# A change to a kernel

A Trainium2 kernel in Tile for eight cores. Each change is traced through the code before it is run; then its result is given, and at the end why.

## The inputs

From the reference program:

~~~python
kernel_name = 'mk_xattn_ffn_d2_seqx_r2_599342'
~~~

The reference program's inputs, by name, type and shape, before any split over the cores:

~~~text
x: bfloat16 [8, 100, 512]
ctx_1024: bfloat16 [8, 722, 512]
L0_xattn_w_q: bfloat16 [512, 512]
L0_xattn_w_k: bfloat16 [512, 512]
L0_xattn_w_v: bfloat16 [512, 512]
L0_xattn_w_o: bfloat16 [512, 512]
L0_ffn_gate_w: bfloat16 [8, 512]
L0_ffn_balance_bias: bfloat16 [8]
L0_ffn_w1: bfloat16 [8, 1024, 512]
L0_ffn_w2: bfloat16 [8, 512, 1024]
L1_xattn_Wq: bfloat16 [512, 512]
L1_xattn_bq: bfloat16 [512]
L1_xattn_Wk: bfloat16 [512, 512]
L1_xattn_bk: bfloat16 [512]
L1_xattn_Wv: bfloat16 [512, 512]
L1_xattn_bv: bfloat16 [512]
L1_xattn_Wo: bfloat16 [512, 512]
L1_xattn_bo: bfloat16 [512]
L1_ffn_Wg: bfloat16 [8, 512]
L1_ffn_ln_scale: bfloat16 [8, 512]
L1_ffn_ln_bias: bfloat16 [8, 512]
L1_ffn_W1: bfloat16 [8, 512, 128]
L1_ffn_b1: bfloat16 [8, 128]
L1_ffn_W2: bfloat16 [8, 128, 512]
L1_ffn_b2: bfloat16 [8, 512]
~~~

## The kernel

This version passes the check below.

~~~python
from concourse import mybir, bass
from concourse.masks import make_identity
BF = mybir.dt.bfloat16
F32 = mybir.dt.float32
U32 = mybir.dt.uint32
AF = mybir.ActivationFunctionType
OP = mybir.AluOpType
AX = mybir.AxisListType
ET = mybir.EngineType
CORES = ("core_a", "core_b", "hbm")
T = 100
D = 512
NK = 722
NKP = 768
KL = NK - 640
HK = 361
NH = 16
E = 8
GROUPS = [list(range(8))]
SCALE = 1.0 / (32.0 ** 0.5)
SHIFT = 32.0
SUM_LO, SUM_HI = 1e-28, 1e34
def input_shard_spec():
    return {
        "x": (CORES, None, None),
        "ctx_1024": (CORES, None, None),
        "L0_ffn_w1": (CORES, None, None),
        "L0_ffn_w2": (CORES, None, None),
    }
def kernel(tc, ins, outs):
    nc = tc.nc
    with tc.sbuf_pool(name="sb", bufs=1) as sb, \
         tc.sbuf_pool(name="rot", bufs=2) as rot, \
         tc.psum_pool(name="ps", bufs=1) as ps, \
         tc.manual_schedule(engines={ET.PE, ET.Activation, ET.DVE, ET.Pool}):
        body(tc, nc, ins, outs, sb, rot, ps)
def body(tc, nc, ins, outs, sb, rot, ps):
    def one(shape=(128, 512), dt=F32):
        return ps.tile(list(shape), dt, name="one", tag="one", bufs=3)
    def two():
        return ps.tile([128, 2, 512], F32, name="two", tag="two", bufs=2)
    turn_no = [0]
    def flat():
        turn_no[0] += 1
        return two()[:, 0, :] if turn_no[0] % 5 in (2, 4) else one()[:]
    def load_t(src, rows, name, eng=nc.sync):
        t = sb.tile([128, src.shape[-1] // 128, rows], BF, name=name)
        eng.dma_start_transpose(out=t[:], in_=src)
        return t
    ctx = ins["ctx_1024"]
    CA = 368
    ctxT = sb.tile([128, 4, NKP], BF, name="ctxT")
    nc.sync.dma_start_transpose(out=ctxT[:, :, 0:CA], in_=ctx[0, 0:CA, :])
    wk, wq = ins["L0_xattn_w_k"], ins["L0_xattn_w_q"]
    wk0 = [load_t(wk[0:256, :], 256, "wk00")]
    xb = sb.tile([T, D], BF, name="xb")
    nc.scalar.dma_start(out=xb[:], in_=ins["x"][0])
    ct2 = sb.tile([2, D], BF, name="ct2")
    nc.scalar.dma_start(out=ct2[:], in_=ctx[0, 720:722, :])
    nc.sync.dma_start_transpose(out=ctxT[:, :, CA:720], in_=ctx[0, CA:720, :])
    wq0 = [load_t(wq[0:256, :], 256, "wq00")]
    wk0.append(load_t(wk[256:512, :], 256, "wk01"))
    wq0.append(load_t(wq[256:512, :], 256, "wq01"))
    wv0 = load_t(ins["L0_xattn_w_v"][:, :], 512, "wv0")
    wo0 = load_t(ins["L0_xattn_w_o"][:, :], 512, "wo0")
    wv1 = load_t(ins["L1_xattn_Wv"][:, :], 512, "wv1")
    w1T = load_t(ins["L0_ffn_w1"][0], 1024, "w1T")
    w2T = load_t(ins["L0_ffn_w2"][0], 512, "w2T")
    wk1 = load_t(ins["L1_xattn_Wk"][:, :], 512, "wk1")
    wq1 = load_t(ins["L1_xattn_Wq"][:, :], 512, "wq1")
    wo1 = load_t(ins["L1_xattn_Wo"][:, :], 512, "wo1")
    W1f = sb.tile([128, E, 4, 128], BF, name="W1f")
    W2f = sb.tile([128, E, D], BF, name="W2f")
    nc.scalar.preload_act_table_set("natural_log_exp_and_others")
    ident = sb.tile([128, 128], BF, name="ident")
    make_identity(nc, ident[:])
    ones = sb.tile([128, 512], BF, name="ones")
    nc.vector.memset(ones[:], 1.0)
    nc.vector.memset(ctxT[:, :, NK:NKP], 0.0)
    pts = [sb.tile([128, 12, 128], BF, name=f"pt{i}") for i in range(6)]
    for t in pts:
        nc.vector.memset(t[:, :, T:128], 0.0)
    small = sb.tile([32, D], BF, name="small")
    for i, nm in enumerate(("L0_ffn_gate_w", "L1_ffn_Wg", "L1_ffn_ln_scale", "L1_ffn_ln_bias")):
        nc.gpsimd.dma_start(out=small[8 * i:8 * i + 8, :], in_=ins[nm][:, :])
    small2 = sb.tile([20, 128], BF, name="small2")
    for i, nm in enumerate(("L1_xattn_bq", "L1_xattn_bk", "L1_xattn_bv")):
        nc.gpsimd.dma_start(out=small2[4 * i:4 * i + 4, :], in_=ins[nm][:].rearrange("(a b) -> a b", b=128))
    nc.gpsimd.dma_start(out=small2[12:20, :], in_=ins["L1_ffn_b1"][:, :])
    k0, k1 = [sb.tile([128, 4, NKP], BF, name=n) for n in ("k0", "k1")]
    v0, v1 = [sb.tile([128, 6, NH, 33], BF, name=n) for n in ("v0", "v1")]
    oTs = [sb.tile([128, 4, 128], BF, name=f"oT{i}") for i in range(2)]
    for o in oTs:
        nc.gpsimd.memset(o[:, :, T:128], 0.0)
    for k in (k0, k1):
        nc.gpsimd.memset(k[:, :, NK:NKP], 0.0)
    for v in (v0, v1):
        nc.gpsimd.memset(v[:, :, :, 32:33], 1.0)
    bo_all = sb.tile([T, D], BF, name="bo_all")
    nc.gpsimd.dma_start(out=bo_all[:], in_=ins["L1_xattn_bo"][:].rearrange("(a b) -> a b", a=1).to_broadcast([T, D]))
    b2 = sb.tile([8, D], BF, name="b2")
    nc.gpsimd.dma_start(out=b2[:], in_=ins["L1_ffn_b2"][:, :])
    bal = sb.tile([1, E], BF, name="bal")
    nc.gpsimd.dma_start(out=bal[:], in_=ins["L0_ffn_balance_bias"][:].rearrange("(a b) -> a b", a=1))
    iota8 = sb.tile([T, E], F32, name="iota8")
    nc.gpsimd.iota(iota8[:], pattern=[[1, E]], base=0, channel_multiplier=0, allow_small_or_imprecise_dtypes=True)
    def warm(n):
        p = one()
        for i in range(n):
            nc.tensor.matmul(p[:], lhsT=ones[:, 0:128], rhs=ones[:], start=True, stop=True)
    def ln_stats(stats, mv=None, rstd=None):
        if mv is None:
            mv = rot.tile([T, 2], F32, name="bnmv")
            rstd = rot.tile([T, 1], F32, name="rstd")
        nc.vector.bn_aggr(mv[:], stats[:].rearrange("p a b -> p (a b)"))
        lv = rot.tile([T, 1], F32, name="bnlv")
        nc.scalar.activation(lv[:], mv[:, 1:2], AF.Ln, bias=1e-5)
        nc.scalar.activation(rstd[:], lv[:], AF.Exp, scale=-0.5)
        return mv, rstd
    def ln_apply(src, mv, rstd, xh, parts=2):
        n = D // parts
        for c in range(parts):
            cols = slice(n * c, n * c + n)
            nc.vector.tensor_scalar(xh[:, cols], src[:, cols], mv[:, 0:1], rstd[:], op0=OP.subtract, op1=OP.mult)
    def transpose_half(xh, xT, c):
        p = one([128, 2, T], BF)
        for k in range(2):
            nc.tensor.transpose(p[:, k, :], xh[:, (2 * c + k) * 128:(2 * c + k + 1) * 128], ident[0:T, 0:T])
        nc.vector.tensor_copy(xT[:, 2 * c:2 * c + 2, :], p[:])
    def transpose_x(xh, xT, strided=False):
        if not strided:
            for c in range(2):
                transpose_half(xh, xT, c)
            return
        p = one([128, 4, T], BF)
        for k in range(4):
            nc.tensor.transpose(p[:, k, :], xh[:, bass.ds(k, 128, step=4)], ident[0:T, 0:T])
        nc.vector.tensor_copy(xT[:], p[:])
    def q_piece(q, xT, w, wo, o, n, bias):
        p = one([128, n, T])
        for i in range(n):
            for k in range(4):
                nc.tensor.matmul(p[:, i, :], lhsT=w[:, k, wo + 128 * i:wo + 128 * i + 128], rhs=xT[:, k, :],
                                 start=(k == 0), stop=(k == 3))
        if bias is None:
            nc.vector.tensor_copy(q[:, o:o + n, :], p[:])
        else:
            nc.vector.tensor_tensor(q[:, o:o + n, :], p[:], bias[:, o:o + n].unsqueeze(2).to_broadcast([128, n, T]),
                                    op=OP.add)
    def k_mm(c, w, wo, p=None, ks=range(4)):
        if p is None:
            p = one()
        for k in ks:
            nc.tensor.matmul(p[:, 0:HK], lhsT=w[:, k, wo:wo + 128], rhs=ctxT[:, k, HK * c:HK * c + HK],
                             start=(k == 0), stop=(k == 3))
        return p
    def k_ev(kT, o, c, p, bias, eng):
        dst = kT[:, o, HK * c:HK * c + HK]
        if bias is None and eng == "act":
            nc.scalar.copy(dst, p[:, 0:HK])
        elif bias is None:
            nc.vector.tensor_copy(dst, p[:, 0:HK])
        elif eng == "act":
            nc.scalar.activation(dst, p[:, 0:HK], AF.Identity, bias=bias[:, o:o + 1])
        else:
            nc.vector.tensor_scalar(dst, p[:, 0:HK], bias[:, o:o + 1], None, op0=OP.add)
    def k_piece(kT, o, w, wo, bias, eng):
        for c in range(2):
            k_ev(kT, o, c, k_mm(c, w, wo), bias, eng)
    def v_mm(i, w, p=None, ks=range(4)):
        if p is None:
            p = one()
        for k in ks:
            nc.tensor.matmul(p[:], lhsT=ctxT[:, k, 128 * i:128 * i + 128], rhs=w[:, k, :], start=(k == 0),
                             stop=(k == 3))
        return p
    def v_ev(v, i, p, eng):
        dst = v[:, i, :, 0:32]
        src = p[:].rearrange("p (h d) -> p h d", d=32)
        if eng == "act":
            nc.scalar.copy(dst, src)
        else:
            nc.vector.tensor_copy(dst, src)
    class Attn:
        def __init__(self, l, qT, kT, v, w, resid, vbias, strided):
            self.l, self.qT, self.kT, self.v, self.w = l, qT, kT, v, w
            self.resid, self.vbias, self.strided = resid, vbias, strided
            self.oT = oTs[int(l)]
            self.at = sb.tile([T, NH, 32], BF, name="at" + l)
            self.rec = sb.tile([T, NH], F32, name="rec" + l)
            self.mv = sb.tile([T, 2], F32, name="mv" + l)
            self.rstd = sb.tile([T, 1], F32, name="rstd" + l)
            self.xo = sb.tile([T, D], F32, name="xo" + l)
            self.xh = sb.tile([T, D], BF, name="xh" + l)
            self.xT = sb.tile([128, 4, T], BF, name="xT" + l)
        def scores(self, p, split=()):
            g, jj = p // 2, 2 * (p % 2)
            pt = pts[p % 6]
            banks, tiles = {}, {}
            for j in range(2):
                if j in split:
                    banks[j] = [one(), one()]
                else:
                    tiles[j] = two()
                    banks[j] = [tiles[j][:, c, :] for c in range(2)]
            for i in range(6):
                for j in range(2):
                    rows = slice(32 * (jj + j), 32 * (jj + j) + 32)
                    c, s = divmod(i, 3)
                    nc.tensor.matmul(banks[j][c][:, s * T:(s + 1) * T], lhsT=self.kT[rows, g, 128 * i:128 * i + 128],
                                     rhs=self.qT[rows, g, :], start=True, stop=True)
            for j in range(2):
                if j in split:
                    for c in range(2):
                        nc.scalar.activation(pt[:, 6 * j + 3 * c:6 * j + 3 * c + 3, 0:T],
                                             banks[j][c][:, 0:3 * T].rearrange("p (s t) -> p s t", s=3), AF.Exp,
                                             bias=-SHIFT, scale=SCALE)
                else:
                    nc.scalar.activation(pt[:, 6 * j:6 * j + 6, 0:T].rearrange("p (c s) t -> p c s t", c=2),
                                         tiles[j][:, :, 0:3 * T].rearrange("p c (s t) -> p c s t", s=3), AF.Exp,
                                         bias=-SHIFT, scale=SCALE)
        SEG = ((0, 8), (8, 12), (12, 16))
        def values(self, p):
            if p == 6:
                self.acc = one([128, 4, 33])
            elif p in (0, 4):
                self.acc = ps.tile([128, 8, 33], F32, name="acc", tag="acc", bufs=1)
            base = {0: 0, 1: 0, 2: 8, 3: 12}[p // 2] if p >= 4 else 0
            for j in range(2):
                h = 2 * p + j
                for i in range(6):
                    r = KL if i == 5 else 128
                    nc.tensor.matmul(self.acc[:, h - base, :], lhsT=pts[p % 6][0:r, 6 * j + i, :],
                                     rhs=self.v[0:r, i, h, :], start=(i == 0), stop=(i == 5))
        def normalize(self, seg):
            a, b = self.SEG[seg]
            o = self.acc
            nc.vector.reciprocal(self.rec[:, a:b], o[0:T, 0:b - a, 32])
            nc.vector.tensor_tensor(self.at[:, a:b, :], o[0:T, 0:b - a, 0:32],
                                    self.rec[:, a:b].unsqueeze(2).to_broadcast([T, b - a, 32]), op=OP.mult)
        def turn(self, g, n):
            p = one([128, n, T], BF)
            flat = self.at[:].rearrange("t h d -> t (h d)")
            for i in range(n):
                nc.tensor.transpose(p[:, i, :], flat[:, (g + i) * 128:(g + i + 1) * 128], ident[0:T, 0:T])
            dst = self.oT[:, g:g + n, 0:T]
            if self.vbias is None:
                nc.vector.tensor_copy(dst, p[:])
            else:
                nc.vector.tensor_tensor(dst, p[:], self.vbias[:, g:g + n].unsqueeze(2).to_broadcast([128, n, T]),
                                        op=OP.add)
        def count(self):
            self.cb = rot.tile([T, 2, NH], BF, name="cntb")
            nc.gpsimd.tensor_scalar(self.cb[:, 0, :], self.rec[:], 1.0 / SUM_HI, None, op0=OP.is_lt)
            nc.gpsimd.tensor_scalar(self.cb[:, 1, :], self.rec[:], 1.0 / SUM_LO, None, op0=OP.is_gt)
        def flag(self):
            p = one()
            nc.tensor.matmul(p[0:1, 0:2 * NH], lhsT=ones[0:T, 0:1], rhs=self.cb[:].rearrange("t a h -> t (a h)"),
                             start=True, stop=True)
            self.fp = p
        def flag_reduce(self):
            fl = sb.tile([1, 1], mybir.dt.int32, name="flag" + self.l)
            nc.vector.tensor_reduce(out=fl[:], in_=self.fp[0:1, 0:2 * NH], axis=AX.X, op=OP.max)
            return fl
        def o_start(self):
            self.ph = [two(), two()]
            for half in range(2):
                for n, r in enumerate(self.resid):
                    nc.tensor.matmul(self.ph[half][:, 0, 0:256], lhsT=ident[0:T, :],
                                     rhs=r[:, 256 * half:256 * half + 256], start=(n == 0), stop=False)
        def o_part(self, g, half):
            cols = slice(256 * half, 256 * half + 256)
            nc.tensor.matmul(self.ph[half][:, 0, 0:256], lhsT=self.oT[:, g, :], rhs=self.w[:, g, cols],
                             start=False, stop=(g == 3))
        def o_parts(self, gs):
            for g in gs:
                for half in range(2):
                    self.o_part(g, half)
        def o_second(self, gs=(2, 3)):
            self.stats = rot.tile([T, 2, 6], F32, name="bnst")
            for half in range(2):
                cols = slice(256 * half, 256 * half + 256)
                for g in gs:
                    self.o_part(g, half)
                p = self.ph[half][0:T, 0, 0:256]
                nc.vector.bn_stats(self.stats[:, half, :], p)
                nc.scalar.copy(self.xo[:, cols], p)
        def norm_a(self):
            ln_stats(self.stats, self.mv, self.rstd)
        def norm_b(self):
            ln_apply(self.xo[:], self.mv, self.rstd, self.xh, 1 if self.strided else 2)
        def norm_c(self):
            transpose_x(self.xh, self.xT, self.strided)
        def true_max(self):
            flat = self.at[:].rearrange("t h d -> t (h d)")
            with tc.For_i(0, 4) as g:
                gs = bass.ds(g, 1)
                qg = rot.tile([128, T], BF, name="qg_fb", bufs=1)
                kg = rot.tile([128, NK], BF, name="kg_fb", bufs=1)
                vg = rot.tile([128, 6, 4, 33], BF, name="vg_fb", bufs=1)
                ag = rot.tile([T, 128], BF, name="ag_fb", bufs=1)
                nc.vector.tensor_copy(qg[:], self.qT[:, gs, :].rearrange("p a t -> p (a t)"))
                nc.vector.tensor_copy(kg[:], self.kT[:, gs, 0:NK].rearrange("p a t -> p (a t)"))
                nc.vector.tensor_copy(vg[:], self.v[:, :, bass.ds(4 * g, 4), :])
                for j in range(4):
                    rows = slice(32 * j, 32 * j + 32)
                    p = two()
                    for c in range(2):
                        nc.tensor.matmul(p[0:T, c, 0:HK], lhsT=qg[rows, :], rhs=kg[rows, HK * c:HK * c + HK],
                                         start=True, stop=True)
                    nm = rot.tile([T, 1], F32, name="nm_fb")
                    nc.vector.tensor_reduce(out=nm[:], in_=p[0:T, :, 0:HK], axis=AX.XY, op=OP.max, negate=True)
                    nc.vector.tensor_scalar(nm[:], nm[:], SCALE, None, op0=OP.mult)
                    pr = rot.tile([T, NK], BF, name="pr_fb", bufs=1)
                    sm = rot.tile([T, 1], F32, name="sm_fb")
                    nc.scalar.activation(pr[:].rearrange("p (c t) -> p c t", c=2), p[0:T, :, 0:HK], AF.Exp,
                                         bias=nm[:], scale=SCALE, accum_out=sm[:])
                    nc.vector.reciprocal(sm[:], sm[:])
                    pT = one([128, 6, T], BF)
                    for i in range(6):
                        r = KL if i == 5 else 128
                        nc.tensor.transpose(pT[0:r, i, :], pr[:, 128 * i:128 * i + r], ident[0:T, 0:T])
                    pTs = rot.tile([128, 6, T], BF, name="pTs_fb", bufs=1)
                    nc.vector.tensor_copy(pTs[:, 0:5, :], pT[:, 0:5, :])
                    nc.vector.tensor_copy(pTs[0:KL, 5, :], pT[0:KL, 5, :])
                    o = one()
                    for i in range(6):
                        r = KL if i == 5 else 128
                        nc.tensor.matmul(o[0:T, 0:32], lhsT=pTs[0:r, i, :], rhs=vg[0:r, i, j, 0:32],
                                         start=(i == 0), stop=(i == 5))
                    nc.vector.tensor_scalar(ag[:, rows], o[0:T, 0:32], sm[:], None, op0=OP.mult)
                nc.vector.tensor_copy(flat[:, bass.ds(128 * g, 128)], ag[:])
            self.turn(0, 2)
            self.turn(2, 2)
            self.o_start()
            self.o_parts((0, 1))
            self.o_second()
            self.norm_a()
        def fallback(self, fl):
            bad = nc.values_load(fl[0:1, 0:1], min_val=0, max_val=1 << 20, skip_runtime_bounds_check_because="count")
            with tc.If(bad != 0):
                self.true_max()
    warm(9)
    q0 = sb.tile([128, 4, T], BF, name="q0")
    xha = sb.tile([T, D], BF, name="xha")
    xTa = sb.tile([128, 4, T], BF, name="xTa")
    sta = rot.tile([T, 2, 6], F32, name="bnst")
    for c in range(2):
        nc.vector.bn_stats(sta[:, c, :], xb[:, 256 * c:256 * c + 256])
    mva, rsa = ln_stats(sta)
    ln_apply(xb[:], mva, rsa, xha)
    pct = one([128, 4, 2], BF)
    for k in range(4):
        nc.tensor.transpose(pct[:, k, :], ct2[:, k * 128:(k + 1) * 128], ident[0:2, 0:2])
    nc.vector.tensor_copy(ctxT[:, :, 720:722], pct[:])
    k_ev(k0, 0, 0, k_mm(0, wk0[0], 0), None, "dve")
    k_ev(k0, 1, 0, k_mm(0, wk0[0], 128), None, "act")
    transpose_x(xha, xTa)
    k_ev(k0, 0, 1, k_mm(1, wk0[0], 0), None, "dve")
    k_ev(k0, 1, 1, k_mm(1, wk0[0], 128), None, "act")
    q_piece(q0, xTa, wq0[0], 0, 0, 2, None)
    a0 = Attn("0", q0, k0, v0, wo0, [xb], None, False)
    a0.scores(0)
    k_piece(k0, 2, wk0[1], 0, None, "dve")
    a0.scores(1)
    q_piece(q0, xTa, wq0[1], 0, 2, 2, None)
    k_ev(k0, 3, 0, k_mm(0, wk0[1], 128), None, "dve")
    a0.scores(2)
    k_ev(k0, 3, 1, k_mm(1, wk0[1], 128), None, "dve")
    v_ev(v0, 0, v_mm(0, wv0), "dve")
    a0.scores(3)
    for i in (1, 2):
        v_ev(v0, i, v_mm(i, wv0), "dve")
    a0.scores(4)
    for i in (3, 4):
        v_ev(v0, i, v_mm(i, wv0), "dve")
    a0.scores(5)
    v_ev(v0, 5, v_mm(5, wv0), "dve")
    p = one([128, 4, 32], BF)
    for k in range(4):
        nc.tensor.transpose(p[:, k, :], small[:, k * 128:(k + 1) * 128], ident[0:32, 0:32])
    smT = sb.tile([128, 4, 32], BF, name="smT")
    nc.scalar.copy(smT[:], p[:])
    p = one([128, 4, 32], BF)
    for k in range(4):
        nc.tensor.transpose(p[:, k, :], small[:, bass.ds(k, 128, step=4)], ident[0:32, 0:32])
    smTs = sb.tile([128, 4, 32], BF, name="smTs")
    nc.scalar.copy(smTs[:], p[:])
    p = one([128, 32], BF)
    nc.tensor.transpose(p[:, 0:20], small2[:], ident[0:20, 0:20])
    s2T = sb.tile([128, 20], F32, name="s2T")
    nc.scalar.copy(s2T[:], p[:, 0:20])
    a0.values(0)
    a0.values(1)
    a0.scores(6)
    a0.values(2)
    a0.values(3)
    a0.normalize(0)
    v_ev(v1, 0, v_mm(0, wv1), "dve")
    a0.scores(7)
    a0.values(4)
    a0.values(5)
    a0.turn(0, 2)
    a0.normalize(1)
    a0.values(6)
    a0.values(7)
    a0.normalize(2)
    a0.count()
    a0.turn(2, 1)
    a0.o_start()
    a0.o_parts((0,))
    a0.turn(3, 1)
    a0.o_parts((1,))
    a0.flag()
    a0.o_parts((2,))
    fl0 = a0.flag_reduce()
    a0.o_second((3,))
    a0.norm_a()
    a0.fallback(fl0)
    a0.norm_b()
    v_ev(v1, 1, v_mm(1, wv1), "act")
    v_ev(v1, 2, v_mm(2, wv1), "act")
    a0.norm_c()
    x1, xT1 = a0.xo, a0.xT
    xall = sb.tile([128, E, 4 * T], BF, name="xall")
    with tc.collective(replica_groups=GROUPS, shared_outs=[xall[:]], sems=1) as cc:
        (recv,) = cc.sems
        inc = cc.remote_dma_broadcast_einops(xall[:], xT1[:].rearrange("p k t -> p (k t)"), remote_sem=recv,
                                             repeat="R p f -> S p R f")
        cc.wait_inc(recv, inc, acquire=[xall[:]])
    lg0 = sb.tile([T, E], F32, name="lg0")
    p = one()
    for k in range(4):
        nc.tensor.matmul(p[0:T, 0:E], lhsT=xT1[:, k, :], rhs=smT[:, k, 0:8], start=(k == 0), stop=False)
    nc.tensor.matmul(p[0:T, 0:E], lhsT=ones[0:1, 0:T], rhs=bal[:], start=False, stop=True)
    nc.vector.tensor_copy(lg0[:], p[0:T, 0:E])
    m8 = sb.tile([T, 8], F32, name="m8")
    i8 = sb.tile([T, 8], U32, name="i8")
    nc.vector.max_with_indices(m8[:], i8[:], lg0[:])
    ex = sb.tile([T, 2], F32, name="ex")
    nc.scalar.activation(ex[:], m8[:, 0:2], AF.Exp, scale=-1.0)
    i8f = sb.tile([T, 8], F32, name="i8f")
    nc.vector.tensor_copy(i8f[:], i8[:])
    sg = sb.tile([T, 2], F32, name="sg")
    nc.vector.tensor_scalar(sg[:], ex[:], 1.0, None, op0=OP.add)
    nc.vector.reciprocal(sg[:], sg[:])
    den = sb.tile([T, 1], F32, name="den")
    nc.vector.tensor_scalar(den[:], sg[:, 0:1], sg[:, 1:2], 1e-6, op0=OP.add, op1=OP.add)
    nc.vector.reciprocal(den[:], den[:])
    nc.vector.tensor_scalar(sg[:], sg[:], den[:], None, op0=OP.mult)
    c0 = sb.tile([T, E], F32, name="c0")
    c1 = sb.tile([T, E], F32, name="c1")
    nc.vector.tensor_scalar(c0[:], iota8[:], i8f[:, 0:1], sg[:, 0:1], op0=OP.is_equal, op1=OP.mult)
    nc.vector.tensor_scalar(c1[:], iota8[:], i8f[:, 1:2], sg[:, 1:2], op0=OP.is_equal, op1=OP.mult)
    combb = sb.tile([T, E], BF, name="combb")
    nc.vector.tensor_tensor(combb[:], c0[:], c1[:], op=OP.add)
    for i in (3, 4, 5):
        v_ev(v1, i, v_mm(i, wv1), "act")
    def spread(src, c, p):
        for e in range(4 * c, 4 * c + 4):
            nc.tensor.matmul(p[:, (e % 4) * T:(e % 4 + 1) * T], lhsT=src[:, e:e + 1].to_broadcast([T, 128]),
                             rhs=ident[0:T, 0:T], start=True, stop=True)
        return p[:, 0:4 * T].rearrange("p (e t) -> p e t", t=T)
    def acc_bank():
        return ps.tile([128, 512], F32, name="acc", tag="acc", bufs=1)
    xav = xall[:].rearrange("p r (k t) -> p r k t", k=4)
    hT = sb.tile([128, 8, 800], BF, name="hT")
    def h_piece(m):
        for c in range(2):
            p = flat()
            for k in range(4):
                nc.tensor.matmul(p[:, 0:400], lhsT=w1T[:, k, m * 128:(m + 1) * 128],
                                 rhs=xav[:, 4 * c:4 * c + 4, k, :], start=(k == 0), stop=(k == 3))
            nc.scalar.activation(hT[:, m, 400 * c:400 * c + 400], p[:, 0:400], AF.Silu)
    h_piece(0)
    nc.scalar.dma_start(out=W1f[:], in_=ins["L1_ffn_W1"].rearrange("e (p k) h -> p e k h", k=4))
    cb = sb.tile([128, E, T], BF, name="cb")
    for c in range(2):
        nc.vector.tensor_copy(cb[:, 4 * c:4 * c + 4, :], spread(combb, c, acc_bank()))
        if c == 0:
            h_piece(1)
    cball = sb.tile([128, E, T], BF, name="cball")
    with tc.collective(replica_groups=GROUPS, shared_outs=[cball[:]], sems=1) as cc:
        (recv,) = cc.sems
        inc = cc.remote_dma_broadcast_einops(cball[:], cb[:], remote_sem=recv, rearrange="R p S t -> S p R t")
        cc.wait_inc(recv, inc, acquire=[cball[:]])
    W1s = sb.tile([128, E, 4, 128], BF, name="W1s")
    lnsb = sb.tile([128, E, 4], BF, name="lnsb")
    nc.gpsimd.tensor_copy(lnsb[:], smTs[:, :, 16:24].rearrange("p k e -> p e k"))
    for e in range(E):
        nc.gpsimd.tensor_tensor(W1s[:, e], W1f[:, e], lnsb[:, e, :].unsqueeze(2).to_broadcast([128, 4, 128]),
                                op=OP.mult)
    for m in range(2, 8):
        h_piece(m)
        if m == 4:
            nc.scalar.dma_start(out=W2f[:], in_=ins["L1_ffn_W2"].rearrange("e h d -> h e d"))
    nc.scalar.preload_act_table_set("natural_log_exp_and_others")
    def split(src, l, eng=nc.vector):
        hi = sb.tile([T, D], BF, name="hi" + l)
        lo = sb.tile([T, D], BF, name="lo" + l)
        eng.tensor_copy(hi[:], src[:])
        eng.tensor_tensor(lo[:], src[:], hi[:], op=OP.subtract)
        return [hi, lo]
    x1s = split(x1, "1")
    x2 = sb.tile([T, D], F32, name="x2")
    st2 = rot.tile([T, 4, 6], F32, name="bnst2")
    def y_piece(dt, yT, slot):
        for c in range(2):
            p = flat()
            for m in range(8):
                nc.tensor.matmul(p[:, 0:400], lhsT=w2T[:, m, dt * 128:(dt + 1) * 128],
                                 rhs=hT[:, m, 400 * c:400 * c + 400], start=(m == 0), stop=(m == 7))
            nc.vector.tensor_tensor(yT[:, 4 * c:4 * c + 4, slot, :],
                                    p[:, 0:400].rearrange("p (s t) -> p s t", t=T),
                                    cball[:, 4 * c:4 * c + 4, :], op=OP.mult)
    def send_back(yT, yall):
        with tc.collective(replica_groups=GROUPS, shared_outs=[yall[:]], sems=1) as cc:
            (recv,) = cc.sems
            inc = cc.remote_dma_broadcast_einops(yall[:].rearrange("p r k t -> p r (k t)"),
                                                 yT[:].rearrange("p r k t -> p r (k t)"), remote_sem=recv,
                                                 rearrange="R p S f -> S p R f")
            cc.wait_inc(recv, inc, acquire=[yall[:]])
    def combine(yall, dts):
        p = one()
        cols = slice(dts[0] * 128, (dts[-1] + 1) * 128)
        n = 128 * len(dts)
        for i, r in enumerate(x1s):
            nc.tensor.matmul(p[0:T, 0:n], lhsT=ident[0:T, 0:T], rhs=r[:, cols], start=(i == 0), stop=False)
        for s, dt in enumerate(dts):
            for e in range(E):
                nc.tensor.matmul(p[0:T, s * 128:(s + 1) * 128], lhsT=yall[:, e, s, :], rhs=ident[:],
                                 start=False, stop=(e == E - 1 and dt == dts[-1]))
        for s, dt in enumerate(dts):
            nc.vector.bn_stats(st2[:, dt, :], p[0:T, s * 128:(s + 1) * 128])
        nc.scalar.copy(x2[:, cols], p[0:T, 0:n])
    parts = ((0, 1, 2), (3,))
    yTs = [sb.tile([128, E, len(d), T], BF, name=f"yT{i}") for i, d in enumerate(parts)]
    yalls = [sb.tile([128, E, len(d), T], BF, name=f"yall{i}") for i, d in enumerate(parts)]
    for s, dt in enumerate(parts[0]):
        y_piece(dt, yTs[0], s)
    send_back(yTs[0], yalls[0])
    y_piece(3, yTs[1], 0)
    send_back(yTs[1], yalls[1])
    kb = s2T[:, 4:8]
    def k1_half(o, c, eng):
        k_ev(k1, o, c, k_mm(c, wk1, 128 * o), kb, eng)
    def hidden_bias(es):
        for e in es:
            for k in range(4):
                nc.tensor.matmul(phb[:, e:e + 1], lhsT=W1f[:, e, k, :], rhs=smTs[:, k, 24 + e:25 + e],
                                 start=(k == 0), stop=(k == 3))
    combine(yalls[0], parts[0])
    k1_half(0, 0, "act")
    combine(yalls[1], parts[1])
    xhb = sb.tile([T, D], BF, name="xhb")
    xTb = sb.tile([128, 4, T], BF, name="xTb")
    mvb, rsb = ln_stats(st2)
    k1_half(0, 1, "act")
    ln_apply(x2[:], mvb, rsb, xhb)
    k1_half(1, 0, "act")
    phb = acc_bank()
    transpose_half(xhb, xTb, 0)
    hidden_bias((0, 1))
    transpose_half(xhb, xTb, 1)
    hidden_bias((2, 3))
    pk = k_mm(1, wk1, 128, None, (0, 1))
    q1 = sb.tile([128, 4, T], BF, name="q1")
    q_piece(q1, xTb, wq1, 0, 0, 2, s2T[:, 0:4])
    k_ev(k1, 1, 1, k_mm(1, wk1, 128, pk, (2, 3)), kb, "dve")
    bvf = s2T[:, 8:12]
    a1 = Attn("1", q1, k1, v1, wo1, None, bvf, True)
    hidden_bias((4, 5))
    a1.scores(0)
    hidden_bias((6, 7))
    q_piece(q1, xTb, wq1, 256, 2, 2, s2T[:, 0:4])
    a1.scores(1, (0,))
    hbT = sb.tile([128, E], BF, name="hbT")
    nc.vector.tensor_tensor(hbT[:], phb[:, 0:E], s2T[:, 12:20], op=OP.add)
    k1_half(2, 0, "dve")
    a1.scores(2, (1,))
    nc.gpsimd.tensor_tensor(a1.xo[:], x2[:], bo_all[:], op=OP.add)
    a1.resid = split(a1.xo, "2", nc.gpsimd)
    a1.values(0)
    k1_half(2, 1, "dve")
    a1.scores(3)
    a1.values(1)
    k1_half(3, 0, "dve")
    a1.scores(4, (0,))
    a1.values(2)
    k1_half(3, 1, "dve")
    a1.scores(5, (1,))
    a1.values(3)
    a1.normalize(0)
    a1.scores(6)
    oneh = sb.tile([E, E, T], BF, name="oneh")
    nc.gpsimd.tensor_copy(oneh[:], ident[0:E, 0:E].unsqueeze(2).to_broadcast([E, E, T]))
    a1.values(4)
    a1.turn(0, 2)
    a1.scores(7, (0,))
    a1.values(5)
    a1.normalize(1)
    p = one([128, 128], BF)
    nc.tensor.transpose(p[0:E, :], hbT[:], ident[:])
    hb = sb.tile([E, 128], BF, name="hb")
    nc.vector.tensor_copy(hb[:], p[0:E, :])
    a1.values(6)
    a1.values(7)
    a1.normalize(2)
    a1.count()
    a1.turn(2, 1)
    a1.o_start()
    a1.o_parts((0,))
    a1.turn(3, 1)
    a1.o_parts((1,))
    a1.flag()
    a1.o_parts((2,))
    fl1 = a1.flag_reduce()
    a1.o_second((3,))
    warm(6)
    a1.norm_a()
    a1.fallback(fl1)
    a1.norm_b()
    warm(1)
    a1.norm_c()
    x3, xT3 = a1.xo, a1.xT
    gl = sb.tile([128, E, T], BF, name="gl")
    gm = sb.tile([128, E, T], BF, name="gm")
    phs = [one(), one()]
    for c in range(2):
        nc.tensor.matmul(phs[c][:, 0:400], lhsT=hb[:], rhs=oneh[:, 4 * c:4 * c + 4, :], start=True, stop=False)
    p = one()
    for k in range(4):
        nc.tensor.matmul(p[0:T, 0:E], lhsT=xT3[:, k, :], rhs=smTs[:, k, 8:16], start=(k == 0), stop=(k == 3))
    lg1 = sb.tile([T, E], F32, name="lg1")
    nc.vector.tensor_copy(lg1[:], p[0:T, 0:E])
    n8 = sb.tile([T, 8], F32, name="n8")
    j8 = sb.tile([T, 8], U32, name="j8")
    nc.vector.max_with_indices(n8[:], j8[:], lg1[:])
    sel = sb.tile([T, E], BF, name="sel")
    nc.vector.tensor_scalar(sel[:], iota8[:], j8[:, 0:1], None, op0=OP.is_equal)
    def hidden(c):
        p = phs[c]
        for e in range(4 * c, 4 * c + 4):
            for k in range(4):
                nc.tensor.matmul(p[:, (e % 4) * T:(e % 4 + 1) * T], lhsT=W1s[:, e, k, :], rhs=xT3[:, k, :],
                                 start=False, stop=(k == 3 and e == 4 * c + 3))
        nc.scalar.activation(gl[:, 4 * c:4 * c + 4, :].rearrange("p e t -> p (e t)"), p[:, 0:400], AF.Gelu)
    hidden(0)
    hidden(1)
    pst = two()[:].rearrange("p a b -> p (a b)").bitcast(BF)
    nc.tensor.transpose(pst[0:E, 0:T], sel[:], ident[0:T, 0:T])
    selT = sb.tile([E, T], BF, name="selT")
    nc.vector.tensor_copy(selT[:], pst[0:E, 0:T])
    pms = [spread(sel, 0, one()[:]), spread(sel, 1, acc_bank()[:])]
    for c in range(4):
        nc.vector.tensor_tensor(gm[:, 2 * c:2 * c + 2, :], pms[c // 2][:, 2 * (c % 2):2 * (c % 2) + 2, :],
                                gl[:, 2 * c:2 * c + 2, :], op=OP.mult)
    HD = D // 2
    po = [two()[:, 0, :], two()[:, 0, :]]
    for half in range(2):
        nc.tensor.matmul(po[half][0:T, 0:HD], lhsT=selT[:], rhs=b2[:, half * HD:(half + 1) * HD], start=True,
                         stop=False)
    for c, half in ((c, half) for c in range(4) for half in range(2)):
        for e in range(2 * c, 2 * c + 2):
            nc.tensor.matmul(po[half][0:T, 0:HD], lhsT=gm[:, e, :], rhs=W2f[:, e, half * HD:(half + 1) * HD],
                             start=False, stop=(e == E - 1))
    x4 = [sb.tile([T, HD], BF, name=f"x4{half}") for half in range(2)]
    oall = [sb.tile([128, E, HD], BF, name=f"oall{half}") for half in range(2)]
    with tc.collective(replica_groups=GROUPS, shared_outs=[o[0:T] for o in oall], sems=2) as cc:
        incs = []
        for half in range(2):
            nc.vector.tensor_tensor(x4[half][:], po[half][0:T, 0:HD], x3[:, half * HD:(half + 1) * HD], op=OP.add)
            incs.append(cc.remote_dma_broadcast_einops(oall[half][0:T], x4[half][:], remote_sem=cc.sems[half],
                                                       repeat="R p f -> S p R f"))
        for half in range(2):
            cc.wait_inc(cc.sems[half], incs[half], acquire=[oall[half][0:T]])
    for half, eng in enumerate((nc.sync, nc.scalar)):
        cols = slice(half * HD, (half + 1) * HD)
        eng.dma_start(out=outs[0][:, :, cols].rearrange("r p f -> p r f"), in_=oall[half][0:T])
~~~

## The check

Each version is built for the chip and then run in the instruction-level simulator with its race detector on. The run must end, and the outputs must be finite and agree with the reference within bounds. A version can fail by a data race, a semaphore race, a deadlock, NaN or inf, wrong values, a read of memory that it has not written, or a refusal by the build. The simulator fills memory that was never written with NaN and refuses most reads of bytes that still belong to an earlier tile. Tile gives a tile its slot at its first write; tiles of one tag take their slots in the order in which the code first writes them, while other ready work may be reordered; a deadlock over slots is found when the kernel is built. The race detector takes semaphore waits and drains, with what follows from them, as order. Queue order serves between TensorE's matmuls and transposes, except in the row-tile case below; on another engine it does not order a compute instruction's write after an earlier compute instruction's read, whatever the distance. It also counts as data races, when nothing orders them, two engines on one PSUM bank and 32-partition quadrant, reads included; two matmuls from different row tiles of one tiling mode into one bank and quadrant; and two Pool instructions in which different Q7 cores both read or both write the same 16 partitions, the cores being counted from each operand's start partition. A wait on an engine's compute instruction covers its earlier compute instructions. Most reads of SBUF or PSUM bytes last written under another tensor's name are refused, padding included.

## Change 1, to the kernel above

~~~diff
--- before.py
+++ after.py
@@ -39,6 +39,8 @@
         return ps.tile(list(shape), dt, name="one", tag="one", bufs=3)
     def two():
         return ps.tile([128, 2, 512], F32, name="two", tag="two", bufs=2)
+    def acc_bank():
+        return ps.tile([128, 512], F32, name="acc", tag="acc", bufs=1)
     turn_no = [0]
     def flat():
         turn_no[0] += 1
@@ -357,8 +359,8 @@
     k_ev(k0, 1, 0, k_mm(0, wk0[0], 128), None, "act")
     transpose_x(xha, xTa)
     k_ev(k0, 0, 1, k_mm(1, wk0[0], 0), None, "dve")
+    q_piece(q0, xTa, wq0[0], 0, 0, 2, None)
     k_ev(k0, 1, 1, k_mm(1, wk0[0], 128), None, "act")
-    q_piece(q0, xTa, wq0[0], 0, 0, 2, None)
     a0 = Attn("0", q0, k0, v0, wo0, [xb], None, False)
     a0.scores(0)
     k_piece(k0, 2, wk0[1], 0, None, "dve")
@@ -415,10 +417,11 @@
     a0.o_parts((2,))
     fl0 = a0.flag_reduce()
     a0.o_second((3,))
+    pv = v_mm(1, wv1, acc_bank())
     a0.norm_a()
     a0.fallback(fl0)
     a0.norm_b()
-    v_ev(v1, 1, v_mm(1, wv1), "act")
+    v_ev(v1, 1, pv, "act")
     v_ev(v1, 2, v_mm(2, wv1), "act")
     a0.norm_c()
     x1, xT1 = a0.xo, a0.xT
@@ -461,8 +464,6 @@
             nc.tensor.matmul(p[:, (e % 4) * T:(e % 4 + 1) * T], lhsT=src[:, e:e + 1].to_broadcast([T, 128]),
                              rhs=ident[0:T, 0:T], start=True, stop=True)
         return p[:, 0:4 * T].rearrange("p (e t) -> p e t", t=T)
-    def acc_bank():
-        return ps.tile([128, 512], F32, name="acc", tag="acc", bufs=1)
     xav = xall[:].rearrange("p r (k t) -> p r k t", k=4)
     hT = sb.tile([128, 8, 800], BF, name="hT")
     def h_piece(m):
~~~

### Trace

1. The hunks, in order.
 - Hunk 1 defines `acc_bank()` beside `one` and `two`: tag `acc`, bufs=1, [128, 512] F32.
 - Hunk 2 moves `q_piece(q0, xTa, wq0[0], 0, 0, 2, None)` ahead of `k_ev(k0, 1, 1, ...)`, touching tag `one` and `q0[:, 0:2]`.
 - Hunk 3 issues `pv = v_mm(1, wv1, acc_bank())` after `a0.o_second((3,))`; the eviction `v_ev(v1, 1, pv, "act")` stays after the fallback. The tile's tag goes from `one` to `acc`.
 - Hunk 4 deletes the later definition of `acc_bank`.

2. Names. Hunk 1's function uses only `ps` and `F32`, both in scope in `body`. Later callers (`spread(combb, c, acc_bank())`, `phb = acc_bank()`, `spread(sel, 1, acc_bank()[:])`) find the earlier definition, which has the same body. `pv` collides with no other name. `v_mm` skips `p = one()` when p is given and uses `p[:]`, and `v_ev` uses `p[:].rearrange(...)`, so a tile is the right kind of argument.

3. PSUM space. `one` takes 3 banks, `two` 2 × 2 = 4, and `acc` 1: eight in all. A [128, 512] F32 tile is 2048 bytes, one bank, and [128, 8, 33] is 1056 bytes padded to one bank. The sum does not move.

4. Hunk 2: do data still precede their readers? `q_piece` reads `xTa`, written by `transpose_x(xha, xTa)` just above, and `wq0[0]`, whose DMA was issued in the load section. It writes `q0[:, 0:2, :]`, read first by `a0.scores(0)`, which still follows. `k_ev(k0, 1, 1, ...)` writes `k0[:, 1, 361:722]`; `scores(0)` and `scores(1)` have g = 0, and `scores(2)` is the first with g = 1. All three readers come after their writers in the code.

5. Hunk 2: can three `one` slots block under the fixed engine orders? First writes now run: k_mm(0), k_mm(0), two transposes, k_mm(1) for `k0[:,0]`, q, k_mm(1) for `k0[:,1]`. Each is evicted by a DVE or ACT instruction that follows its own matmuls and needs no later PE work. DVE order is the k0 copy, then the q copy; ACT holds only the last copy here. Each slot's release waits on earlier instructions alone, so no cycle forms.

6. Hunk 3: who holds the single `acc` slot when `pv` is written? In a0, p = 0 takes it for heads 0–7, and `normalize(0)` reads it. p = 4 takes it again for heads 8–11, with base 8 and columns 0..3, and `normalize(1)` reads it. p = 6 uses `one([128, 4, 33])`, so `normalize(2)` is elsewhere. The last reader of the second acc tile is therefore `normalize(1)` on DVE, well before `o_second`. The matmul waits on that release, and DVE reaches it without needing `pv`.

7. Who takes `acc` after `pv`? Next is `spread(combb, 0, acc_bank())`, later than `v_ev(v1, 1, pv, "act")` in both PE and ACT order. Before it comes the If. `true_max` allocates `two()` and `one(...)` only, `turn` uses `one`, and `o_start` uses `two`; nothing inside asks for `acc`. Holding the slot across the branch therefore blocks nothing.

8. Is the PE-to-ACT dependence kept across `tc.If(bad != 0)`? Both writer and reader lie outside the block, and Tile generates the wait for a tile's accessors. If the body is taken, its `For_i` back edge by default drains and barriers, which only adds order. The two `ph` tiles were read by `bn_stats` and `nc.scalar.copy` before the If, so the fallback's own `two()` calls find slots.

9. Bank contents and conflicts. `v_mm` runs k = 0..3 with start at k = 0, covers all 512 columns and 128 partitions, and `v_ev` reads exactly those. The Trainium skill says a `first_mm` clears its whole bank and quadrants; no other accumulation is open in the acc bank, since heads 8–11 ended with stop and were read. The open `ph` groups finished in other banks. ACT and DVE activity in `norm_a` touches SBUF only. Contraction is over all 128 rows, so no small row tile is introduced.

10. Operands. `ctxT[:, k, 128:256]` was filled by the first two transposes' loads, being under column 368. `wv1` was already used by `v_mm(0, wv1)`. The eviction destination `v1[:, 1, :, 0:32]` is unchanged and is first read by `a1.values(0)`.

11. Weighing: no place was found that fails. The riskiest new access is the early `pv` write into the one `acc` bank, closed by `a0.normalize(1)` having read the prior tile and by `true_max` requesting no `acc`. The forecast is a pass, with slight residual doubt over a PSUM tile live across the branch.

Verdict before the run: it passes the check (chance of passing: 92 in 100).

### Result

The version passed the check.

## Why change 1 passed

A near version deadlocked:

~~~text
concourse.bass_interp.DeadlockException: Deadlock detected!
Tile one_675 (needed by I-645, BassTileConditionalBlock from kernel.py::341) is waiting for a slot of tag 'one' (without tag= or offset=, a tile's tag is its name) of pool 'ps' (bufs=3); only 1 of that tag's slots is held (by one_629), but this control-flow block can't start until as many are free as its body uses.
If the tiles on a line above must be live at the same time, raise bufs= for their tag or give some of them another tag.
Core 0, ins I-807, InstTensorScalarPtr from kernel.py::124 deadlocked waiting for instruction I-803, InstBNStatsAggregate from kernel.py::115 to complete in instruction I-807
[cut]
~~~

From that version to this one:

~~~diff
--- before.py
+++ after.py
@@ -40,4 +40,6 @@
     def two():
         return ps.tile([128, 2, 512], F32, name="two", tag="two", bufs=2)
+    def acc_bank():
+        return ps.tile([128, 512], F32, name="acc", tag="acc", bufs=1)
     turn_no = [0]
     def flat():
@@ -416,5 +418,5 @@
     fl0 = a0.flag_reduce()
     a0.o_second((3,))
-    pv = v_mm(1, wv1)
+    pv = v_mm(1, wv1, acc_bank())
     a0.norm_a()
     a0.fallback(fl0)
@@ -463,6 +465,4 @@
                              rhs=ident[0:T, 0:T], start=True, stop=True)
         return p[:, 0:4 * T].rearrange("p (e t) -> p e t", t=T)
-    def acc_bank():
-        return ps.tile([128, 512], F32, name="acc", tag="acc", bufs=1)
     xav = xall[:].rearrange("p r (k t) -> p r k t", k=4)
     hT = sb.tile([128, 8, 800], BF, name="hT")
~~~

The place most at risk is `a0.fallback(fl0)`, because `pv` is written before it and evicted after it, by `v_ev(v1, 1, pv, "act")`. The deciding rule comes from the message: a control-flow block cannot start until as many slots of a tag are free as its body uses.

In the near version, `pv = v_mm(1, wv1)` took a tile of tag `one`. The message says that the conditional block needs tag `one` (bufs=3) while just one slot is held, by `one_629`. The message does not name `pv`, but that tile is `pv`: no other `one` tile is written before the block and read after it, and moving `pv` to another tag is the only change of allocation between the two versions. Two free slots were not enough, so the body counts as using three, in line with the `one(...)` calls in `true_max` and `turn`. The holder is released only by an eviction placed after the block, so the wait closes a cycle.

Here `pv = v_mm(1, wv1, acc_bank())` puts the tile in tag `acc`. The body makes `two()` and `one(...)` tiles in PSUM and no `acc` tile, so the held slot is not counted against it. The earlier `acc` tile is free once `a0.normalize(1)` has read it, and the next user, `spread(combb, c, acc_bank())`, comes after the eviction. The earlier definition of `acc_bank` makes the name available at the call.

On a chip. No chip run of this version is shown, and a pass in the simulator leaves that open.

The trace in hindsight. Step 7 decided it: no `acc` request inside the branch, and the next one after the eviction. It did not know that the block needs its slots free at the start, but its fact meets that rule; the result settles the closing doubt about a PSUM tile live across the branch.

Step 5, "ACT holds only the last copy here": of the tiles listed, `k_ev(k0, 1, 0, ...)` is on "act" too, so two copies, and DVE holds five; the sentence fits only the last three tiles. No cycle results.

Step 7, "`two()` and `one(...)` only": `true_max` also makes `rot` tiles in SBUF; in PSUM the claim holds. Its "in both PE and ACT order" is loose: the spread's matmuls are on PE and the eviction is on ACT, so what orders them is the wait for the slot, and the conclusion stands.

Step 10, "filled by the first two transposes' loads": columns 128 to 256 lie below 368, so the one load into `ctxT[:, :, 0:CA]` fills them.

To carry over. With the engine orders fixed, when a PSUM tile is written before a `tc.If` and read only after it, count the slots of its tag that the body uses: they must be free before the block starts, so a tile placed that way needs a tag with enough slots to spare or one that the body does not use.
